# A change to a kernel

A Trainium2 kernel in Tile. Each change is traced through the code before it is run; then its result is given, and at the end why.

## The inputs

From the reference program:

~~~python
kernel_name = 'mk_metaformer_d2_conv_nhwc128_524ca1'
~~~

The reference program's inputs, by name, type and shape:

~~~text
x: float32 [4, 64, 64, 128]
L0_conv_w_qkv: float32 [128, 384]
L0_conv_w_out: float32 [128, 128]
L0_conv_b_out: float32 [128]
L0_ffn_W: float32 [128, 128]
L0_ffn_V: float32 [128, 128]
L0_ffn_gamma: float32 [128]
L0_ffn_beta: float32 [128]
L1_conv_in_proj_w: float32 [512, 128]
L1_conv_conv_w: float32 [256, 1, 3, 3]
L1_conv_conv_b: float32 [256]
L1_conv_x_proj_w: float32 [4, 40, 256]
L1_conv_dt_proj_w: float32 [4, 256, 8]
L1_conv_dt_proj_b: float32 [4, 256]
L1_conv_A_logs: float32 [1024, 16]
L1_conv_Ds: float32 [1024]
L1_conv_norm_g: float32 [256]
L1_conv_norm_b: float32 [256]
L1_conv_out_proj_w: float32 [128, 256]
L1_ffn_gate_w: float32 [64, 128]
L1_ffn_gate_b: float32 [64]
L1_ffn_weight1: float32 [64, 129, 512]
L1_ffn_weight2: float32 [64, 513, 128]
~~~

## The kernel

This version passes the check below. Parts that the changes do not touch are left out, as marked.

~~~python
from contextlib import ExitStack
import concourse.bass as bass
import concourse.tile as tile
from concourse import mybir
from concourse._compat import with_exitstack
from concourse.masks import make_identity
F32 = mybir.dt.float32
AF = mybir.ActivationFunctionType
ALU = mybir.AluOpType
AX = mybir.AxisListType
PSUM = bass.MemoryType.PSUM
DRAM = bass.MemoryType.DRAM
P = 128
B, HW, C = 4, 64, 128
L = HW * HW
CH = 512
NCH = L // CH
RPC = CH // HW
# ... lines 19 to 32 stand in the diff
    return slice(t * P, (t + 1) * P)
def backwards(ap):
    *outer, (step, n) = ap.ap
    return bass.AP(ap.tensor, ap.offset + step * (n - 1), [*outer, [-step, n]])
def layer_norm(nc, ps, work, mean_of, x, out, eps):
    n = len(x)
    mean = ps.tile([P, CH], F32, tag="mm", name="ln_mean")
    for i in range(n):
        nc.tensor.matmul(mean, mean_of, x[i], start=i == 0, stop=i == n - 1)
    centred = work.tile([P, n, CH], F32, tag="ln_c", name="ln_centred")
    for i in range(n):
        nc.vector.tensor_sub(centred[:, i, :], x[i], mean)
    square = work.tile([P, n, CH], F32, tag="ln_s", name="ln_square")
    nc.scalar.activation(square, centred, AF.Square)
    var = ps.tile([P, CH], F32, tag="mm", name="ln_var")
# ... lines 48 to 50 left out
    nc.scalar.activation(sd, var, AF.Sqrt, bias=eps)
    nc.vector.reciprocal(sd, sd)
    for i in range(n):
        nc.vector.tensor_mul(out[i], centred[:, i, :], sd)
class Norms:
    def __init__(self, nc, cst, ident, channels, banks=4):
        self.nc, self.banks = nc, banks
        self.mean_of = constant(nc, cst, 1.0 / channels, "norm_mean", (P, P))
        self.mean_at = constant(nc, cst, 0.0, "norm_mean_at", (P, NCH // 4, 32))
        self.row = cst.tile([P, NCH // 4, P], F32, name="norm_row")
        for a in range(NCH // 4):
            nc.vector.memset(self.mean_at[:, a, a : a + 1], 1.0 / channels)
            for g in range(4):
                rows = slice(32 * g, 32 * g + 32)
                at = 32 * g + a
                nc.vector.tensor_copy(
                    self.row[rows, a, :], ident[rows, at : at + 1].to_broadcast([32, P])
                )
    def begin(self, ps, bufs):
        return ps.tile([P, CH], F32, tag="norm", name="norm_var", bufs=bufs)
    def centre(self, ps, work, var, a, xs, centred):
        nc, n = self.nc, len(xs[0])
        square = work.tile([P, 4, n, CH], F32, tag="norm_s", name="norm_square")
        for g in range(4):
            mean = ps.tile([P, CH], F32, tag="mm", name="norm_mean_ps", bufs=self.banks)
            for i in range(n):
                nc.tensor.matmul(mean, self.mean_of, xs[g][i], start=i == 0, stop=i == n - 1)
            for i in range(n):
                nc.vector.tensor_sub(centred[g][i], xs[g][i], mean)
                nc.scalar.activation(square[:, g, i, :], centred[g][i], AF.Square)
        for i in range(n):
            for g in range(4):
                nc.tensor.matmul(
# ... lines 84 to 87 left out
                    stop=a == NCH // 4 - 1 and i == n - 1,
                )
    def end(self, work, var, eps):
        r = work.tile([P, CH], F32, tag="norm_r", name="norm_r")
        self.nc.scalar.activation(r, var, AF.Sqrt, bias=eps)
        self.nc.vector.reciprocal(r, r)
        return r
    def scale(self, ps, r, a, centred):
        nc = self.nc
        step = 4 if self.banks > 3 else 2
        for first in range(0, 4, step):
            each = {}
            for g in range(first, first + step):
                rows = slice(32 * g, 32 * g + 32)
                each[g] = ps.tile([P, CH], F32, tag="mm", name="norm_each", bufs=self.banks)
                nc.tensor.matmul(each[g], self.row[rows, a, :], r[rows], start=True, stop=True)
            for g in each:
                for c in centred[g]:
                    nc.vector.tensor_mul(c, c, each[g])
def constant(nc, pool, value, name, shape=(P, 1)):
    t = pool.tile(list(shape), F32, name=name, tag=name)
    nc.vector.memset(t, value)
    return t
def loaded(nc, pool, src, name):
    t = pool.tile(list(src.shape), F32, name=name, tag=name)
# ... lines 113 to 115 left out
def attention(ctx, tc, a, x1):
    nc = tc.nc
    flag = ctx.enter_context(tc.tile_pool(name="at_f", bufs=1)).tile(
# ... lines 119 to 124 left out
def attention_of_small(ctx, tc, a, x1, flag):
    nc = tc.nc
    cst = ctx.enter_context(tc.tile_pool(name="at_c", bufs=1))
    NJ = L // P
# ... lines 129 to 131 left out
    ident = cst.tile([P, P], F32, name="ident")
# ... lines 133 to 144 left out
    largest = cst.tile([P, 3, B], F32, name="largest")
    dram = ctx.enter_context(tc.tile_pool(name="at_d", bufs=1, space=DRAM))
    def centred(b, big, work, ps):
        ln = big.tile([P, L], F32, tag="ln", name=f"ln_{b}")
        var = norms.begin(ps, 1)
        for n in range(NCH // 4):
            xs = []
            for c in range(4 * n, 4 * n + 4):
                x = work.tile([P, CH], F32, tag="x", name="x", bufs=8)
                nc.sync.dma_start(x, a["x"][:, b * L + c * CH : b * L + (c + 1) * CH])
                xs.append([x])
            norms.centre(ps, work, var, n, xs, [[ln[:, chunk(4 * n + g)]] for g in range(4)])
        return ln, norms.end(work, var, eps6)
# ... lines 158 to 161 left out
        sums = work.tile([P, 2, NCH], F32, tag="sums", name="sums")
# ... lines 163 to 195 left out
    def attend(stream, work, ps):
# ... lines 197 to 201 left out
        def scores(tag, size):
# ... lines 203 to 223 left out
            at = 0
# ... lines 225 to 252 left out
                nc.vector.tensor_add(total, chunk_state["first"], w)
# ... lines 254 to 277 left out
        def projected(slot, chunk_state):
# ... lines 279 to 291 left out
        turn = 0
        while ready or to_count or to_divide or to_project or later or not state["over"]:
# ... lines 294 to 297 left out
            if counting or (to_project and ending):
                slot = ps.tile([P, 3, CH], F32, tag="sb", name="sb")
                after = []
                if counting:
                    _, chunk_state, t, total = to_count.pop(0)
# ... lines 303 to 314 left out
            for tile_done in done:
                if added(*tile_done):
                    chunk_state, t, _ = tile_done
# ... lines 318 to 325 left out
    with (
        tc.tile_pool(name="ap_b", bufs=2) as big,
        tc.tile_pool(name="ap_w", bufs=2) as work,
        tc.tile_pool(name="ap_p", bufs=2, space=PSUM) as ps,
    ):
# ... lines 331 to 339 left out
        bound = cst.tile([P, 1], F32, name="bound")
# ... lines 341 to 346 left out
    with (
        tc.tile_pool(name="aa_b", bufs=2) as big,
        tc.tile_pool(name="aa_w", bufs=2) as work,
        tc.tile_pool(name="aa_p", bufs=1, space=PSUM) as ps,
        tc.manual_schedule(),
    ):
        def load(b):
            got = []
            for name, d in zip("qkv", kept[b]):
                t = big.tile(list(d.shape), F32, tag=name, name=f"{name}_at_{b}")
                nc.sync.dma_start(t, d)
                got.append(t)
            return got
# ... lines 360 to 369 left out
def attention_of_any(ctx, tc, a, x1):
    nc = tc.nc
    cst = ctx.enter_context(tc.tile_pool(name="at_c", bufs=1))
    big = ctx.enter_context(tc.tile_pool(name="at_b", bufs=2))
    work = ctx.enter_context(tc.tile_pool(name="at_w", bufs=2))
    dram = ctx.enter_context(tc.tile_pool(name="at_d", bufs=2, space=DRAM))
    ps = ctx.enter_context(tc.tile_pool(name="at_p", bufs=2, space=PSUM))
    ident = cst.tile([P, P], F32, name="ident")
# ... lines 378 to 385 left out
    NJ = L // P
    def load(b):
        x = big.tile([P, L], F32, tag="x", name=f"x_{b}")
        nc.sync.dma_start(x, a["x"][:, b * L : (b + 1) * L])
        ln = big.tile([P, L], F32, tag="ln", name=f"ln_{b}", bufs=1)
        for c in range(NCH):
            layer_norm(nc, ps, work, mean_of, [x[:, chunk(c)]], [ln[:, chunk(c)]], eps6)
        return x, ln
# ... lines 394 to 401 left out
            sums = work.tile([P, NCH], F32, tag="sums", name="sums")
            for c in range(NCH):
                pt = ps.tile([P, CH], F32, tag="mm", name="qk_ps")
# ... lines 405 to 425 left out
            pt = ps.tile([P, 8, 2, DH], F32, tag="mm", name="v_ps")
# ... lines 427 to 436 left out
    def attend(b, p, x, q, k, v):
        part = work.tile([P, 2, NJ, NCH], F32, tag="part", name="part", bufs=1)
# ... lines 439 to 451 left out
        nc.vector.tensor_reduce(top, part, AX.X, ALU.max, negate=True)
        for i in range(2):
            pt = ps.tile([P, CH], F32, tag="mm", name="top_ps")
# ... lines 455 to 498 left out
            pt = ps.tile([P, CH], F32, tag="mm", name="o_ps")
# ... lines 500 to 523 left out
def rnn(ctx, tc, a, x1, x2):
    nc = tc.nc
    cst = ctx.enter_context(tc.tile_pool(name="rn_c", bufs=1))
    ident = cst.tile([P, P], F32, name="ident")
# ... lines 528 to 531 left out
    half = constant(nc, cst, 0.5, "half")
# ... lines 533 to 538 left out
    work = ctx.enter_context(tc.tile_pool(name="rn_w", bufs=2))
# ... lines 540 to 552 left out
    with tc.tile_pool(name="rn_p", bufs=2, space=PSUM) as ps:
        pt = ps.tile([P, CH], F32, tag="one", name="guess_ps", bufs=1)
# ... lines 555 to 557 left out
        for c in range(NCH):
            for b in range(B):
                nc.scalar.activation(
# ... lines 561 to 563 left out
                    bias=guess,
                )
            for sweep in range(SWEEPS):
                for b in range(B):
# ... lines 568 to 578 left out
                    nc.vector.tensor_reduce(
                        moved[:, c * B + b : c * B + b + 1],
                        change,
                        AX.X,
# ... lines 583 to 589 left out
        most = cst.tile([P, 1], F32, name="most")
        nc.vector.reduce_max(most, moved, axis=AX.X)
        pt = ps.tile([P, CH], F32, tag="one", name="most_ps", bufs=1)
        nc.tensor.matmul(pt[0:1, :P], most, ident, start=True, stop=True)
        far = cst.tile([1, 1], F32, name="far")
        nc.vector.reduce_max(far, pt[0:1, :P], axis=AX.X)
        flag = cst.tile([1, 1], mybir.dt.int32, name="flag")
        nc.vector.tensor_scalar(flag, far, SETTLED, None, ALU.is_gt)
    with tc.If(nc.values_load(flag) > 0):
        one_by_one(tc, ident, vt, z, y, x1, x2)
def rnn_inputs(ctx, tc, a, x1, ident, eps5, z, stats):
    nc = tc.nc
    cst = ctx.enter_context(tc.tile_pool(name="ri_c", bufs=1))
    work = ctx.enter_context(tc.tile_pool(name="ri_w", bufs=2))
    ps = ctx.enter_context(tc.tile_pool(name="ri_p", bufs=2, space=PSUM))
    norms = Norms(nc, cst, ident, C)
    w_ffn = loaded(nc, cst, a["w_ffn"], "w_ffn")
    def centred(b):
        ln = work.tile([P, L], F32, tag="ln", name="ln_o")
        var = norms.begin(ps, 2)
        for n in range(NCH // 4):
            xs = []
            for c in range(4 * n, 4 * n + 4):
                x = work.tile([P, CH], F32, tag="x", name="x_wx", bufs=8)
                nc.sync.dma_start(x, x1[b][:, chunk(c)])
                xs.append([x])
            norms.centre(ps, work, var, n, xs, [[ln[:, chunk(4 * n + g)]] for g in range(4)])
        return ln, norms.end(work, var, eps5)
    ahead = centred(0)
    for b in range(B):
        ln, r = ahead
        if b + 1 < B:
            ahead = centred(b + 1)
        for c in range(NCH):
            if c % 4 == 0:
                norms.scale(ps, r, c // 4, [[ln[:, chunk(c + g)]] for g in range(4)])
            pt = ps.tile([P, CH], F32, tag="wx", name="wx_ps")
            nc.tensor.matmul(pt, w_ffn, ln[:, chunk(c)], start=True, stop=True)
            nc.scalar.copy(z[:, b, chunk(c)], pt)
            nc.vector.bn_stats(stats[:, b * NCH + c, :], z[:, b, chunk(c)])
def one_by_one(tc, ident, vt, z, y, x1, x2):
    nc = tc.nc
    with (
        tc.tile_pool(name="ob_w", bufs=2) as work,
        tc.tile_pool(name="ob_p", bufs=3, space=PSUM) as ps,
    ):
        steps = CH // B
        seq = z.rearrange("p b t -> p t b")
        done = y.rearrange("p b t -> p t b")
        for c in range(L // steps):
            pt = ps.tile([P, steps, B], F32, tag="step", name="step")
# ... lines 641 to 656 left out
                    skip_group_check=True,
                )
                nc.scalar.activation(done[:, t + 1, :], pt[:, s, :], AF.Sigmoid)
        for b in range(B):
            for c in range(NCH):
                x = work.tile([P, CH], F32, tag="x", name="x_one")
                nc.sync.dma_start(x, x1[b][:, chunk(c)])
                nc.vector.tensor_add(x, x, y[:, b, 1 + c * CH : 1 + (c + 1) * CH])
# ... lines 665 to 670 stand in the diff
            [dram.tile([P, ND, LP], F32, tag=f"{name}{b}{o}", name=f"{name}_{b}_{o}") for o in "rc"]
            for b in range(B)
        ]
    us, ys = stored("u"), stored("y")
    gates = [
        [dram.tile([P, ND, CH], F32, tag=f"z{b}{c}", name=f"z_{b}_{c}") for c in range(NCH)]
# ... lines 677 to 683 stand in the diff
    nc = tc.nc
    cst = ctx.enter_context(tc.tile_pool(name="si_c", bufs=1))
    big = ctx.enter_context(tc.tile_pool(name="si_b", bufs=1))
    work = ctx.enter_context(tc.tile_pool(name="si_w", bufs=2))
    ps = ctx.enter_context(tc.tile_pool(name="si_p", bufs=3, space=PSUM))
    ident = cst.tile([P, P], F32, name="ident")
    make_identity(nc, ident)
    norms = Norms(nc, cst, ident, C, banks=3)
    eps6 = constant(nc, cst, 1e-6, "eps6")
    w_in = loaded(nc, cst, a["w_in"], "w_in")
    w_conv = loaded(nc, cst, a["w_conv"], "w_conv")
    zeros = constant(nc, cst, 0.0, "zeros", (P, LP - L))
# ... lines 696 to 700 left out
    for i in range(4):
        rows = slice(32 * i, 32 * i + 32)
# ... lines 703 to 708 left out
    def centred(b):
        ln = big.tile([P, L], F32, tag="ln", name=f"ln_{b}", bufs=2)
        var = norms.begin(ps, 1)
        for n in range(NCH // 4):
            xs = []
            for c in range(4 * n, 4 * n + 4):
                x = work.tile([P, CH], F32, tag="x", name="x", bufs=6)
                nc.sync.dma_start(x, x2[b][:, chunk(c)])
                xs.append([x])
            yield
            yield
            norms.centre(ps, work, var, n, xs, [[ln[:, chunk(4 * n + g)]] for g in range(4)])
            yield
            yield
        centres[b] = ln, norms.end(work, var, eps6)
    def projected(b):
        ln, r = centres[b]
        xin = xins[b] = big.tile([P, ND, L], F32, tag="xin", name=f"xin_{b}", bufs=2)
        for c in range(NCH):
            if c % 4 == 0:
                norms.scale(ps, r, c // 4, [[ln[:, chunk(c + g)]] for g in range(4)])
            z = work.tile([P, ND, CH], F32, tag="z", name="z")
            for h in range(2 * ND):
                pt = ps.tile([P, CH], F32, tag="mm", name="in_ps")
# ... lines 733 to 736 left out
                    nc.vector.tensor_copy(xin[:, h, chunk(c)], pt)
                else:
                    nc.scalar.activation(z[:, h - ND, :], pt, AF.Silu)
            nc.sync.dma_start(gates[b][c], z)
            yield
    def convolved(b):
        for h in range(ND):
# ... lines 744 to 750 stand in the diff
                    pt = ps.tile([P, 4, CH], F32, tag="conv", name="conv_ps", bufs=1)
                    pt = [pt[:, r, :] for r in range(4)]
                for n, (dy, dx) in enumerate(taps):
                    left, right = max(0, -dx), min(HW, HW - dx)
                    for i in range(4):
                        first = (c0 + i) * RPC
                        top, end = max(first, -dy), min(first + RPC, HW - dy)
                        for r in range(4):
                            rows = slice(32 * r, 32 * r + 32)
                            to = pt[r][32 * i : 32 * i + 32, :].rearrange("p (h w) -> p h w", w=HW)
                            nc.tensor.matmul(
                                to[:, top - first : end - first, left:right],
                                diag[rows, h, 3 * (dy + 1) + dx + 1, :],
                                image[rows, top + dy : end + dy, left + dx : right + dx],
                                start=n == 0,
                                stop=n == len(taps) - 1,
                            )
                for r in range(4):
                    for i in range(4):
                        rows = slice(32 * i, 32 * i + 32)
                        nc.scalar.activation(
                            u[32 * r : 32 * r + 32, chunk(c0 + i)],
                            pt[r][rows, :],
                            AF.Silu,
                            bias=b_conv[rows, h, r : r + 1],
                        )
                yield
            by_columns = big.tile([P, L], F32, tag="uc", name=f"uc_{b}", bufs=2)
            nc.gpsimd.tensor_copy(
                by_columns.rearrange("p (w h) -> p w h", w=HW),
                u.rearrange("p (h w) -> p w h", w=HW),
            )
            for o, t in enumerate((u, by_columns)):
# ... lines 784 to 798 stand in the diff
        for other in others:
# ... lines 800 to 818 stand in the diff
    ident32 = cst.tile([P, 32], F32, name="ident32")
    fold = cst.tile([P, HALF], F32, name="fold")
    for i in range(4):
        rows = slice(32 * i, 32 * i + 32)
        nc.vector.tensor_copy(ident32[rows], ident[rows, rows])
    for i in range(2):
        rows = slice(HALF * i, HALF * i + HALF)
        nc.vector.tensor_copy(fold[rows], ident[rows, rows])
    w_x = loaded(nc, cst, a["w_x"], "w_x")
    w_dt = cst.tile([P, K, P], F32, name="w_dt")
    one = cst.tile([P, 1], F32, name="one")
    nc.vector.reduce_sum(one, ident[:, R : R + 1 + DT_ROWS[1] : DT_ROWS[1]], axis=AX.X)
    for h, row in enumerate(DT_ROWS):
# ... lines 832 to 834 left out
    nc.scalar.activation(na, na, AF.Exp)
    nc.vector.tensor_scalar_mul(na, na, -1.0)
    skip = cst.tile([P, ND], F32, name="skip")
    nc.vector.reduce_sum(skip, ds.rearrange("p k h -> p h k"), axis=AX.X)
    skips = cst.tile([P, ND, HALF], F32, name="skips")
    for h in range(ND):
        nc.vector.tensor_scalar_mul(skips[:, h], fold, skip[:, h : h + 1])
    decays = cst.tile([P, RINGS[0] * 2 * LANE + 1], F32, name="decays")
    nc.vector.memset(decays, 0.0)
    states = cst.tile([P, RINGS[1] * 2 * LANE], F32, name="states")
# ... lines 845 to 850 stand in the diff
        n = slots[id(ring)]
        if n % (3 * NB) == 0:
            return (t.pair[0].g % (n // NB) * NB + t.nth) * 2 * LANE
        return t.p % n * 2 * LANE
    def window_of(ring, rows, g, n, at, other):
        places = [slot_of(ring, g.tiles[g.v.blocks.index(i)]) + g.h * LANE for i in range(NB)]
        first = ring[rows, places[0] + n * (T + 1) + at :]
        of = bass.AP(
            ring.tensor, first.offset, [first.ap[0], [places[1] - places[0], NB], [1, T]]
# ... lines 860 to 888 stand in the diff
            nc.tensor.matmul(
# ... lines 890 to 896 stand in the diff
            v.c_rows.rearrange("i n t -> n i t"),
            xd[64 : 64 + N].rearrange("n (i t) -> n i t", i=NB),
# ... lines 899 to 933 stand in the diff
            part = b_rows[32 : 32 + N, i].rearrange("n i t -> n (i t)")
# ... lines 935 to 941 stand in the diff
                b_ps[:, i : i + 2]
                .rearrange("p s (n o) -> p (s n) o", o=1)
# ... lines 944 to 972 stand in the diff
            self.v, self.h, self.q, self.g = v, h, q, g
            self.start = NB * g + g % 2
            self.tiles = []
        def decay(self, n):
            v = self.v
            at = 4 * self.q + n
            scale = na[:, v.k, self.h, at : at + 1]
            to, dt = window_of(decays, slice(0, P), self, n, 1, v.dt[:, self.h])
            nc.scalar.activation(to, dt, AF.Exp, scale=scale)
    class Tile:
        def __init__(self, p, pair, nth):
            self.p, self.pair, self.nth = p, pair, nth
            self.v, self.q = pair[0].v, pair[0].q
            self.block = self.v.blocks[nth]
            self.c_at = p % C_RING * 4 * T
        def load(self):
            nc.sync.dma_start(
                c_ring[:, self.c_at : self.c_at + 4 * T],
                self.v.c_rows[self.block, 4 * self.q : 4 * self.q + 4, :]
                .rearrange("(o n) t -> o (n t)", o=1)
                .to_broadcast([P, 4 * T]),
            )
        def fill(self):
            self.db = ps.tile([P, 2 * CH], F32, tag="db", name="db")
# ... lines 997 to 1008 stand in the diff
                        v.dtu[rows, h, s, :],
                        b[rows, s, 4 * self.q : 4 * self.q + 4, :],
                        start=True,
                        stop=True,
                    )
                if y is not None:
                    rows = slice(32 * idle, 32 * idle + 32)
                    nc.tensor.matmul(
                        y[:, idle // 2, :P], zeros[rows], zeros[rows], start=False, stop=False
                    )
# ... lines 1019 to 1035 stand in the diff
                order(self.slot(states)),
                order(self.slot(decays, 1 if self.v.back else 0)),
                order(self.db[:, SKIP:][:, : 2 * LANE]),
                0.0,
                ALU.mult,
                ALU.add,
            )
        def carry_out(self):
            if self.nth == NB - 1:
                nc.scalar.copy(self.carry(), self.edge(self.slot(states), self.v.outof))
        def times_c(self):
            first = c_ring[:, self.c_at :]
            c = bass.AP(
                c_ring.tensor, first.offset, [first.ap[0], [0, ND], [T, 4], [1, T]]
            )
            h, to = (
                self.slot(ring).rearrange("p (l n t) -> p l n t", n=4, t=T + 1)[
                    :, :, :, self.v.data
                ]
                for ring in (states, products)
            )
            nc.gpsimd.tensor_mul(to, h, c)
    summed = [None]
    def sum_of(pair, n):
        v, q = pair[0].v, pair[0].q
        if q == 0 and n == 0:
            v.y = ps.tile([P, 2, CH], F32, tag="y", name="y", bufs=1)
            summed.append(v.y)
        for r in range(2):
            rows = slice(HALF * r, HALF * r + HALF)
            for h, g in enumerate(pair):
                y = v.y[HALF * h : HALF * h + HALF, r, :W]
                begins = q == 0 and n == 0
                ends = q == Q - 1 and n == 3
                of, to = window_of(products, rows, g, n, v.data.start, y)
                nc.tensor.matmul(to, ident[rows, rows], of, start=begins, stop=ends)
# ... lines 1072 to 1116 stand in the diff
        def projections(p):
            nth, turn = divmod(p + BEFORE, TILES)
            if turn == 0 and nth < len(todo):
                v = todo[nth]
                v.steps, v.starts = project(v), nth * TILES
                v.goes_on = next(v.steps)
                running.append(v)
            for v in list(running):
                while v.goes_on is not None and p - v.starts >= v.goes_on:
                    v.goes_on = next(v.steps, None)
# ... lines 1127 to 1164 stand in the diff
            w, turn = divmod(p - 25, TILES)
            if turn == 0 and w in range(len(todo)):
                finish(todo[w])
        for p in range(-BEFORE, max(at) + 12):
            finished(p)
            if p + 1 in at:
                at[p + 1].fill()
                at[p + 1].carry_in()
            if p - 1 in at:
                at[p - 1].carry_out()
            if p in at:
                at[p].scan()
# ... lines 1177 to 1187 stand in the diff
    cst = ctx.enter_context(tc.tile_pool(name="so_c", bufs=1))
    work = ctx.enter_context(tc.tile_pool(name="so_w", bufs=2))
    ps = ctx.enter_context(tc.tile_pool(name="so_p", bufs=4, space=PSUM))
    ident = cst.tile([P, P], F32, name="ident")
    make_identity(nc, ident)
    norms = Norms(nc, cst, ident, D)
    eps5 = constant(nc, cst, 1e-5, "eps5")
    norm = loaded(nc, cst, a["norm"], "norm")
    w_out = loaded(nc, cst, a["w_out"], "w_out")
    def centred(b):
        by_columns = work.tile([P, ND, L], F32, tag="yc", name=f"yc_{b}", bufs=1)
        nc.sync.dma_start(by_columns, ys[b][1][:, :, :L])
        other = by_columns.rearrange("p d (w h) -> p d h w", w=HW)
        t = work.tile([P, ND, L], F32, tag="t", name=f"ln_y_{b}")
        var = norms.begin(ps, 2)
        for n in range(NCH // 4):
            yn = []
            for c in range(4 * n, 4 * n + 4):
                y = work.tile([P, ND, CH], F32, tag="y", name="y", bufs=5)
                nc.sync.dma_start(y, ys[b][0][:, :, chunk(c)])
                for h in range(ND):
                    rows = y[:, h].rearrange("p (h w) -> p h w", w=HW)
                    nc.vector.tensor_add(rows, rows, other[:, h, c * RPC : (c + 1) * RPC, :])
                yn.append([y[:, h] for h in range(ND)])
            norms.centre(
                ps,
                work,
                var,
                n,
                yn,
                [[t[:, h, chunk(4 * n + g)] for h in range(ND)] for g in range(4)],
            )
        return t, norms.end(work, var, eps5)
    ahead = centred(0)
    for b in range(B):
        ln, r = ahead
        if b + 1 < B:
            ahead = centred(b + 1)
        for c in range(NCH):
            t = ln[:, :, chunk(c)]
            if c % 4 == 0:
                norms.scale(
# ... lines 1230 to 1233 left out
            for h in range(ND):
                nc.scalar.activation(
# ... lines 1236 to 1238 left out
                    scale=norm[:, 0, h : h + 1],
                    bias=norm[:, 1, h : h + 1],
# ... lines 1241 to 1252 left out
def experts(ctx, tc, a, x3, out):
    nc = tc.nc
    cst = ctx.enter_context(tc.tile_pool(name="ex_c", bufs=1))
    big = ctx.enter_context(tc.tile_pool(name="ex_b", bufs=1))
    work = ctx.enter_context(tc.tile_pool(name="ex_w", bufs=2))
    ps = ctx.enter_context(tc.tile_pool(name="ex_p", bufs=4, space=PSUM))
    dram = ctx.enter_context(tc.tile_pool(name="ex_d", bufs=1, space=DRAM))
    ident = cst.tile([P, P], F32, name="ident")
    make_identity(nc, ident)
    norms = Norms(nc, cst, ident, C)
    eps5 = constant(nc, cst, 1e-5, "eps5")
# ... lines 1264 to 1267 left out
    short = ctx.enter_context(ExitStack())
    passing = short.enter_context(tc.tile_pool(name="ex_s", bufs=1))
# ... lines 1270 to 1272 left out
    for pair in range(B // 2):
# ... lines 1274 to 1293 left out
                pt = ps.tile([P, CH], F32, tag="mm", name="gate_ps")
# ... lines 1295 to 1298 left out
        nc.scalar.activation(logits, logits, AF.Exp, bias=t[:, 0:1], accum_out=t[:, 1:2])
# ... lines 1300 to 1315 left out
                pl = ps.tile([P, 4, P], F32, tag="mm", name="ln_t_ps")
# ... lines 1317 to 1331 left out
    G, AHEAD = 4, 6
# ... lines 1333 to 1336 left out
    def load(n):
        if n >= 2 * SETS:
            return
        s, layer = order_of_use[n]
        w = fetched.tile([P, G, HID], F32, tag="weights", name="weights")
        nc.sync.dma_start(w, a[f"w{layer + 1}"][:, G * s : G * s + G, :])
        weights[layer * SETS + s] = w
# ... lines 1344 to 1351 left out
        pt = ps.tile([P, HID], F32, tag="mm", name="h_ps")
# ... lines 1353 to 1363 left out
    def turned(s, h):
        pt = ps.tile([P, NHC, G, 32], F32, tag="mm", name="h_t_ps")
# ... lines 1366 to 1370 left out
        bias = b1[:, :, G * s : G * s + G].rearrange("p n (g o) -> p n g o", o=1)
# ... lines 1372 to 1400 left out
    for pair in range(B // 2):
# ... lines 1402 to 1408 left out
    for pair in range(B // 2):
# ... lines 1410 to 1413 left out
                po = ps.tile([P, CH], F32, tag="mm", name="scatter_ps")
# ... lines 1415 to 1423 left out
def model(tc, a, out):
    with tc.tile_pool(name="between", bufs=1, space=DRAM) as pool:
        def images(name):
# ... lines 1427 to 1434 left out
def laid_out(i):
# ... lines 1436 to 1439 left out
    def each_head(w):
        pair = heads_of(w)
# ... lines 1442 to 1448 left out
        for row in DT_ROWS:
            out[:, row : row + R] = w[:, :R]
        return out
    def turned(w):
# ... lines 1453 to 1507 left out
~~~

## The check

Each version is built for the chip and then run in the instruction-level simulator with its race detector on. The run must end, and the outputs must be finite and agree with the reference within bounds. A version can fail by a data race, a semaphore race, a deadlock, NaN or inf, wrong values, a read of memory that it has not written, or a refusal by the build. The simulator fills memory that was never written with NaN and refuses most reads of bytes that still belong to an earlier tile. Tile gives a tile its slot at its first write; tiles of one tag take their slots in the order in which the code first writes them, while other ready work may be reordered; a deadlock over slots is found when the kernel is built. The race detector takes semaphore waits and drains, with what follows from them, as order. Queue order serves between TensorE's matmuls and transposes, except in the row-tile case below; on another engine it does not order a compute instruction's write after an earlier compute instruction's read, whatever the distance. It also counts as data races, when nothing orders them, two engines on one PSUM bank and 32-partition quadrant, reads included; two matmuls from different row tiles of one tiling mode into one bank and quadrant; and two Pool instructions in which different Q7 cores both read or both write the same 16 partitions, the cores being counted from each operand's start partition. A wait on an engine's compute instruction covers its earlier compute instructions. Most reads of SBUF or PSUM bytes last written under another tensor's name are refused, padding included.

## Change 1, to the kernel above

~~~diff
--- before.py
+++ after.py
@@ -19,14 +19,16 @@
 HEADS, DH = 4, 32
 D, N, R, K = 256, 16, 8, 4
 ND = D // P
-NB, BLOCK = 4, 114
+NB, BLOCK = 4, 125
 DT_ROWS = 0, 96
-LP = -(-L // (NB * BLOCK)) * NB * BLOCK
+LP = -(-L // BLOCK) * BLOCK
 E, HID, TOPK = 64, 512, 8
 NHC = HID // P
 SWEEPS = 10
 SETTLED = 2.0**-19
 HIGH_SCORE = 64.0
+MOST = 20.0
+MOST_EXP = 4.0e8
 def chunk(c):
     return slice(c * CH, (c + 1) * CH)
 def tokens(t):
@@ -665,6 +667,7 @@
                 nc.sync.dma_start(x2[b][:, chunk(c)], x)
 @with_exitstack
 def selective_scan(ctx, tc, a, x2, x3):
+    nc = tc.nc
     dram = ctx.enter_context(tc.tile_pool(name="ss_d", bufs=1, space=DRAM))
     def stored(name):
         return [
@@ -677,7 +680,12 @@
         for b in range(B)
     ]
     scan_inputs(tc, a, x2, us, gates)
-    scans(tc, a, us, ys)
+    flag = ctx.enter_context(tc.tile_pool(name="ss_f", bufs=1)).tile(
+        [1, 1], mybir.dt.int32, name="flag"
+    )
+    scans(tc, a, us, ys, flag)
+    with tc.If(nc.values_load(flag) > 0):
+        scans(tc, a, us, ys, None)
     scan_outputs(tc, a, x2, ys, gates, x3)
 @with_exitstack
 def scan_inputs(ctx, tc, a, x2, us, gates):
@@ -744,7 +752,7 @@
             u = big.tile([P, L], F32, tag="u", name=f"u_{b}", bufs=2)
             image = xins[b][:, h, :].rearrange("p (h w) -> p h w", w=HW)
             for c0 in range(0, NCH, 4):
-                if b == B - 1 and c0:
+                if b == images[-1] and c0:
                     pt = [ps.tile([P, CH], F32, tag="mm", name="conv_ps") for _ in range(3)]
                     pt.append(ps.tile([P, CH], F32, tag="norm", name="conv_ps", bufs=1))
                 else:
@@ -784,15 +792,16 @@
                 nc.sync.dma_start(us[b][o][:, h, :L], t)
                 nc.sync.dma_start(us[b][o][:, h, L:], zeros)
     centres, xins = {}, {}
-    for _ in centred(0):
+    images = list(range(B))[::-1]
+    for _ in centred(images[0]):
         pass
-    for b in range(-1, B):
+    for nth in range(-1, B):
         others = [
-            step(n)
-            for step, n in ((projected, b + 1), (centred, b + 2))
+            step(images[n])
+            for step, n in ((projected, nth + 1), (centred, nth + 2))
             if n < B
         ]
-        for _ in convolved(b) if b >= 0 else range(ND * NCH // 4):
+        for _ in convolved(images[nth]) if nth >= 0 else range(ND * NCH // 4):
             for _ in range(2):
                 for other in others:
                     next(other, None)
@@ -800,19 +809,21 @@
             for _ in other:
                 pass
 @with_exitstack
-def scans(ctx, tc, a, us, ys):
+def scans(ctx, tc, a, us, ys, flag):
     nc = tc.nc
     cst = ctx.enter_context(tc.tile_pool(name="sc_c", bufs=1))
     work = ctx.enter_context(tc.tile_pool(name="sc_w", bufs=2))
     dram = ctx.enter_context(tc.tile_pool(name="sc_d", bufs=4, space=DRAM))
     ps = ctx.enter_context(tc.tile_pool(name="sc_p", bufs=2, space=PSUM))
     T, W, NS, Q = BLOCK, NB * BLOCK, 4, N // 4
-    NW = LP // W
+    JB = LP // T
+    NW = B * JB // NB
+    assert NW * NB == B * JB
     TILES = Q * NB
     HALF = P // 2
     LANE = 4 * (T + 1)
     RINGS = 12, 4, 12
-    C_RING = 9
+    C_RING = 8
     SKIP = CH - LANE
     ident = cst.tile([P, P], F32, name="ident")
     make_identity(nc, ident)
@@ -845,6 +856,11 @@
     products = cst.tile([P, RINGS[2] * 2 * LANE], F32, name="products")
     slots = {id(ring): n for ring, n in zip((decays, states, products), RINGS)}
     zeros = constant(nc, cst, 0.0, "zeros", (P, P))
+    carries = cst.tile([P, ND, Q, 4], F32, name="carries")
+    if flag is None:
+        most = constant(nc, cst, MOST, "most")
+    else:
+        largest = cst.tile([P, K * NW], F32, name="largest")
     c_ring = cst.tile([P, C_RING * 4 * T], F32, name="c_ring")
     mm = ps.tile([P, ND, CH], F32, tag="mm", name="mm", bufs=1)
     def slot_of(ring, t):
@@ -860,29 +876,43 @@
         )
         return of, other.rearrange("p (i t) -> p i t", i=NB)
     class Window:
-        def __init__(self, b, k, w):
-            self.b, self.k, self.w = b, k, w
-            self.tokens = slice(w * W, w * W + W)
+        def __init__(self, k, w):
+            self.k = k
             self.back = k >= 2
-            self.first = w == (NW - 1 if self.back else 0)
             self.blocks = list(range(NB))[:: -1 if self.back else 1]
+            begin = JB - 1 if self.back else 0
+            self.begins = [i for i in range(NB) if (w * NB + i) % JB == begin]
+            self.pieces = []
+            for b in range(B):
+                first, end = max(w * W, b * LP), min(w * W + W, (b + 1) * LP)
+                if first < end:
+                    self.pieces.append(
+                        (b, slice(first - b * LP, end - b * LP), slice(first - w * W, end - w * W))
+                    )
             self.data = slice(0, T) if self.back else slice(1, 1 + T)
             self.into = T if self.back else 0
             self.outof = 0 if self.back else T
         def order(self, ap):
             return backwards(ap) if self.back else ap
-    quarters = [0, 32, 64, T - 32]
-    def split(of, to):
-        of = of.rearrange("p (i t) -> p i t", t=T)
-        return (
-            (of[:, :, :96].rearrange("p i (s t) -> p s i t", t=32), to[:, :3]),
-            (of[:, :, T - 32 :], to[:, 3]),
-        )
+    STEP = (T - 32) // (NS - 1)
+    assert STEP * (NS - 1) + 32 == T <= 32 * NS
+    def quartered(of, to, turned):
+        for half in range(2) if turned else (None,):
+            i = NB if half is None else NB // 2
+            yield (
+                to if half is None else to[:, :, 2 * half : 2 * half + 2],
+                bass.AP(
+                    of.tensor,
+                    of.offset + (0 if half is None else (2 - 2 * half) * T),
+                    [of.ap[0], [STEP, NS], [T, i], [1, 32]],
+                ),
+            )
     def project(v):
         k = v.k
         yield -BEFORE
-        v.u = work.tile([P, ND, W], F32, tag="u", name="u", bufs=3)
-        nc.sync.dma_start(v.u, us[v.b][k % 2][:, :, v.tokens])
+        v.u = work.tile([P, ND, W], F32, tag="u", name="u")
+        for b, of, to in v.pieces:
+            nc.sync.dma_start(v.u[:, :, to], us[b][k % 2][:, :, of])
         x_ps = mm[:, 0]
         for h, turn in enumerate((-33, -31)):
             yield turn
@@ -890,7 +920,7 @@
                 x_ps[:, :W], w_x[:, h, k, :], v.u[:, h, :], start=h == 0, stop=h == ND - 1
             )
         yield -30
-        xd = work.tile([P, W], F32, tag="xd", name="xd", bufs=2)
+        xd = work.tile([P, W], F32, tag="xd", name="xd", bufs=1)
         nc.scalar.activation(xd, x_ps[:, :W], AF.Identity, bias=one)
         v.c_rows = dram.tile([NB, N, T], F32, tag="c", name="c_rows")
         nc.sync.dma_start(
@@ -899,35 +929,39 @@
         )
         yield -29
         b_rows = work.tile([32 + N, NS, NB, 32], F32, tag="b_rows", name="b_rows", bufs=1)
-        for of, to in split(xd[32 : 32 + N], b_rows[32:]):
+        for to, of in quartered(xd[32 : 32 + N], b_rows[32:], False):
             nc.scalar.copy(to, of)
-        yield -27
+        yield -23
         pts = mm[:, :, :W]
         for h, row in enumerate(DT_ROWS):
             rows = slice(row, row + R + 1)
             nc.tensor.matmul(pts[:, h], w_dt[rows, k, :], xd[rows], start=True, stop=True)
-        yield -26
+        yield -22
         e = work.tile([P, ND, W], F32, tag="e", name="e", bufs=1)
-        nc.scalar.activation(e, pts, AF.Abs)
-        yield -25
-        v.dt = work.tile([P, ND, W], F32, tag="dt", name="dt", bufs=3)
-        nc.scalar.activation(v.dt, pts, AF.Relu)
-        yield -24
         if v is todo[0]:
             nc.scalar.preload_act_table_set("natural_log_exp_and_others")
-        nc.scalar.activation(e, e, AF.Exp, scale=-1.0)
-        yield -22
-        log_dtu = work.tile([P, ND * NS * P], F32, tag="log", name="log_dtu", bufs=1)
-        log = log_dtu[:, : ND * W].rearrange("p (h t) -> p h t", h=ND)
-        nc.scalar.activation(log, e, AF.Copy, scale=-0.5, bias=1.0)
+        if flag is None:
+            nc.scalar.activation(e, pts, AF.Relu, scale=-1.0, bias=most)
+            nc.scalar.activation(e, e, AF.Exp, scale=-1.0, bias=most)
+        else:
+            nth = todo.index(v)
+            nc.scalar.activation(e, pts, AF.Exp, accum_out=largest[:, nth : nth + 1])
+        low = work.tile([P, ND * NS * P], F32, tag="low", name="low", bufs=1)
+        bound = low[:, : ND * W].rearrange("p (h t) -> p h t", h=ND)
+        nc.scalar.activation(bound, e, AF.Copy, scale=-0.5, bias=1.0)
         yield -21
+        nc.gpsimd.tensor_mul(bound, bound, e)
+        if flag is None:
+            for h in range(ND):
+                nc.vector.tensor_max(bound[:, h], pts[:, h], bound[:, h])
         nc.scalar.activation(pts, e, AF.Ln, bias=1.0)
-        nc.gpsimd.tensor_mul(log, log, e)
-        for h, turn in enumerate((-19, -18)):
+        yield -18
+        v.dt = work.tile([P, ND, W], F32, tag="dt", name="dt")
+        for h, turn in enumerate((-18, -17)):
             yield turn
-            nc.vector.tensor_max(log[:, h], pts[:, h], log[:, h])
-        yield -17
-        nc.gpsimd.tensor_add(v.dt, v.dt, log)
+            nc.vector.tensor_max(v.dt[:, h], pts[:, h], bound[:, h])
+        dtu = work.tile([P, ND, W], F32, tag="e", name="dtu", bufs=1)
+        nc.gpsimd.tensor_mul(dtu, v.dt, v.u)
         yield -15
         b_ps = mm[:, 1, : NS * N].rearrange("p (s n) -> p s n", s=NS)
         for i in range(NS):
@@ -935,7 +969,8 @@
             nc.tensor.transpose(b_ps[:, i, :], part, ident[32 : 32 + N, 32 : 32 + N])
         yield -14
         v.b_diag = work.tile([P, NS, N, 32], F32, tag="b_diag", name="b_diag")
-        for i, turn in ((0, -14), (2, -13)):
+        quarters = work.tile([P, ND, NS, NB, 32], F32, tag="low", name="quarters", bufs=1)
+        for turn, i in ((-14, 0), (-13, 2)):
             yield turn
             nc.vector.tensor_mul(
                 v.b_diag[:, i : i + 2].rearrange("p s n t -> p (s n) t"),
@@ -944,29 +979,22 @@
                 .to_broadcast([P, 2 * N, 32]),
                 ident32.rearrange("p (o t) -> p o t", o=1).to_broadcast([P, 2 * N, 32]),
             )
+            h = i // 2
+            for to, of in quartered(dtu[:, h], quarters[:, h], h):
+                nc.scalar.copy(to, of)
         yield -12
         v.b_other = work.tile([P, NS, N, 32], F32, tag="b_other", name="b_other")
         for r in range(2):
             to, of = (slice(HALF * x, HALF * x + HALF) for x in (r, 1 - r))
             nc.sync.dma_start(v.b_other[to], v.b_diag[of])
-        dtu = log_dtu.rearrange("p (s x t) -> p s x t", s=NS, t=32)
-        dt, u = (of.rearrange("p h t -> p (h t)") for of in (v.dt, v.u))
-        for (x, to), (y, _) in zip(split(dt, dtu), split(u, dtu)):
-            nc.gpsimd.tensor_mul(to, x, y)
-        yield -7
+        yield -11
         v.dtu = work.tile([P, ND, NS, P], F32, tag="dtu_t", name="dtu_t")
         turned = mm.rearrange("p h (s d) -> p h s d", s=NS)
-        for i in range(NS):
-            halves = dtu[:, i].rearrange("p x t -> p (x t)")
-            nc.tensor.transpose(turned[:, 0, i, :], halves[:, :P], ident)
-        for i in range(NS):
-            halves = dtu[:, i].rearrange("p x t -> p (x t)")
-            for r in range(2):
-                to, of = (slice(HALF * x, HALF * x + HALF) for x in (r, 1 - r))
-                nc.tensor.matmul(
-                    turned[to, 1, i, :], halves[:, P:][:, of], ident, start=True, stop=True
-                )
-        yield -5
+        for h in range(ND):
+            for i in range(NS):
+                part = quarters[:, h, i].rearrange("p i t -> p (i t)")
+                nc.tensor.transpose(turned[:, h, i, :], part, ident)
+        yield -10
         nc.scalar.copy(v.dtu, turned)
     class Group:
         def __init__(self, v, h, q, g):
@@ -997,12 +1025,12 @@
             y = summed[-1]
             idle = 2 if self.block % 2 else 1
             v = self.v
-            for s, quarter in enumerate(quarters):
+            for s in range(NS):
                 for h in range(ND):
                     first = 32 * ((self.block + 2 * h) % 4)
                     rows = slice(first, first + 32)
                     bank = self.db[:, SKIP + h * LANE :][:, :LANE]
-                    at = v.data.start + quarter
+                    at = v.data.start + STEP * s
                     b = v.b_other if h else v.b_diag
                     nc.tensor.matmul(
                         bank.rearrange("p (n t) -> p n t", n=4)[:, :, at : at + 32],
@@ -1019,17 +1047,18 @@
         def edge(self, of, at):
             return of[:, : 2 * LANE].rearrange("p (h n t) -> p h n t", h=ND, t=T + 1)[:, :, :, at]
         def carry(self):
-            return self.v.carry[:, :, self.q, :]
+            return carries[:, :, self.q, :]
         def slot(self, ring, shift=0):
             at = slot_of(ring, self) + shift
             return ring[:, at : at + 2 * LANE]
         def carry_in(self):
-            if not self.nth:
-                begin(self.v)
-            nc.scalar.copy(
-                self.edge(self.db[:, SKIP:], self.v.into),
-                self.edge(at[self.p - 2].slot(states), self.v.outof) if self.nth else self.carry(),
-            )
+            if self.block in self.v.begins:
+                before = zeros[:, : 4 * ND].rearrange("p (h n) -> p h n", h=ND)
+            elif self.nth:
+                before = self.edge(at[self.p - 2].slot(states), self.v.outof)
+            else:
+                before = self.carry()
+            nc.scalar.copy(self.edge(self.db[:, SKIP:], self.v.into), before)
         def scan(self):
             order = self.v.order
             nc.vector.tensor_tensor_scan(
@@ -1072,45 +1101,36 @@
         if n == 3:
             summed.append(v.y if q < Q - 1 else None)
     def add_other(v):
-        if v.k == 1:
+        if v.k == 3:
             return
         for r in range(2):
             rows = slice(HALF * r, HALF * r + HALF)
             for h in range(ND):
                 nc.tensor.matmul(
                     v.y[HALF * h : HALF * h + HALF, r, :W],
-                    ident[rows, rows] if v.k else skips[rows, h, :],
-                    (v.other if v.k else v.u)[rows, h, :],
+                    skips[rows, h, :] if v.back else ident[rows, rows],
+                    v.other[rows, h, :],
                     start=False,
                     stop=False,
                 )
     def finish(v):
-        v.sum = work.tile([P, ND, W], F32, tag="sum", name="sum")
+        v.sum = work.tile([P, ND, W], F32, tag="sum", name="sum", bufs=1)
         nc.scalar.copy(v.sum, v.y[:, :, :W])
-        nc.sync.dma_start(ys[v.b][v.k % 2][:, :, v.tokens], v.sum)
+        for b, of, to in v.pieces:
+            nc.sync.dma_start(ys[b][v.k % 2][:, :, of], v.sum[:, :, to])
     todo, pairs, at = [], [], {}
-    for b in range(B):
-        for k in range(K):
-            for w in list(range(NW))[:: -1 if k >= 2 else 1]:
-                v = Window(b, k, w)
-                todo.append(v)
-                for q in range(Q):
-                    pair = [Group(v, h, q, len(pairs)) for h in range(ND)]
-                    pairs.append(pair)
-                    for nth in range(NB):
-                        t = Tile(pair[0].start + 2 * nth, pair, nth)
-                        at[t.p] = t
-                        for g in pair:
-                            g.tiles.append(t)
-    def begin(v):
-        if hasattr(v, "carry"):
-            return
-        before = todo[todo.index(v) - 1]
-        if v.first:
-            v.carry = work.tile([P, ND, Q, 4], F32, tag="carry", name="carry")
-            nc.vector.memset(v.carry, 0.0)
-        else:
-            v.carry = before.carry
+    for k in (2, 3, 0, 1):
+        for w in list(range(NW))[:: -1 if k >= 2 else 1]:
+            v = Window(k, w)
+            todo.append(v)
+            for q in range(Q):
+                pair = [Group(v, h, q, len(pairs)) for h in range(ND)]
+                pairs.append(pair)
+                for nth in range(NB):
+                    t = Tile(pair[0].start + 2 * nth, pair, nth)
+                    at[t.p] = t
+                    for g in pair:
+                        g.tiles.append(t)
     BEFORE = 35
     with tc.manual_schedule():
         running = []
@@ -1127,38 +1147,47 @@
                 if v.goes_on is None:
                     running.remove(v)
         def decay(p):
-            for g, turns in exponentials.get(p % (2 * NB), ()):
-                g += p // (2 * NB) * 2
+            for g, which in exponentials.get(p % TILES, ()):
+                g += p // TILES * Q
                 if g in range(len(pairs)):
-                    for n in turns:
+                    for n in which:
                         pairs[g][n // 4].decay(n % 4)
         exponentials = {
             4: [(2, (0, 1, 2))],
             5: [(2, (3, 4, 5))],
             6: [(2, (6, 7))],
             7: [(3, (0, 1))],
-            0: [(1, (2, 3))],
-            1: [(1, (4, 5))],
-            2: [(1, (6,))],
-            3: [(1, (7,))],
+            8: [(3, (2, 3, 4))],
+            9: [(3, (5, 6, 7))],
+            12: [(4, (0, 1, 2))],
+            13: [(4, (3, 4, 5))],
+            14: [(4, (6, 7))],
+            15: [(5, (0, 1))],
+            0: [(1, (2, 3, 4))],
+            1: [(1, (5, 6, 7))],
         }
         def before(p):
-            v = todo[(p + 4) // TILES] if (p + 4) % TILES == 0 and (p + 4) // TILES in range(len(todo)) else None
-            if v is not None and v.back:
-                v.other = work.tile([P, ND, W], F32, tag="sum", name="other")
-                of = ys[v.b][v.k % 2][:, :, v.tokens]
+            w, turn = divmod(p - 13, TILES)
+            if turn or w not in range(len(todo)) or todo[w].k == 3:
+                return
+            v = todo[w]
+            v.other = work.tile([P, ND, W], F32, tag="sum", name="other", bufs=1)
+            for b, of, to in v.pieces:
+                if v.back:
+                    nc.sync.dma_start(v.other[:, :, to], us[b][v.k % 2][:, :, of])
+                    continue
                 for h in range(ND):
                     for r in range(2):
                         nc.sync.dma_start(
-                            v.other[HALF * r : HALF * r + HALF, h, :],
-                            of[HALF * h : HALF * h + HALF, r, :],
+                            v.other[HALF * r : HALF * r + HALF, h, to],
+                            ys[b][v.k % 2][HALF * h : HALF * h + HALF, r, of],
                         )
         def sums(p):
             g, turn = divmod(p - 10, NB)
             for g, n in ((g, 0), (g, 1)) if turn == 0 else ((g, 2), (g, 3)) if turn == 2 else ():
                 if g in range(len(pairs)):
                     sum_of(pairs[g], n)
-            w, turn = divmod(p - 13, TILES)
+            w, turn = divmod(p - 23, TILES)
             if turn == 0 and w in range(len(todo)):
                 add_other(todo[w])
         def finished(p):
@@ -1177,11 +1206,18 @@
             sums(p)
             if p in at:
                 at[p].times_c()
-            if p + 6 in at:
-                at[p + 6].load()
+            if p + 5 in at:
+                at[p + 5].load()
             before(p)
             decay(p)
             projections(p)
+    if flag is not None:
+        high = cst.tile([P, 1], F32, name="high")
+        nc.vector.reduce_max(high, largest, axis=AX.X)
+        nc.tensor.matmul(mm[0:1, 0, :P], high, ident, start=True, stop=True)
+        far = cst.tile([1, 1], F32, name="far")
+        nc.vector.reduce_max(far, mm[0:1, 0, :P], axis=AX.X)
+        nc.vector.tensor_scalar(flag, far, MOST_EXP, None, ALU.is_gt)
 @with_exitstack
 def scan_outputs(ctx, tc, a, x2, ys, gates, x3):
     nc = tc.nc
~~~

### Trace

1. Hunks in order.
- `BLOCK` 125: T=125, W=500, LP=4125, LANE=504, SKIP=8; `MOST`, `MOST_EXP`.
- `selective_scan`: `nc`, int32 `flag`, second `scans` under `tc.If`.
- `scan_inputs`: images taken 3,2,1,0.
- `scans`: JB=33, NW=33, `C_RING` 8; tiles `carries`, `most`, `largest`.
- `Window`: `begins`, `pieces`; `split` becomes `quartered`, STEP=31.
- `project`: `u` and `dt` at bufs 2, `xd` at 1; new softplus; `dtu` on tag `e`, `quarters` on tag `low`; new turns on `mm`; 8 transposes.
- `fill`: columns `STEP * s`. `carry_in`: zeros, neighbour or `carries`.
- `add_other`, `finish`, `before`: tag `sum` at bufs 1; k order 2,3,0,1.
- `exponentials` over 16 turns; `load` at p+5; flag tail on `mm[0:1, 0, :P]`.

2. Shapes. 31·3+32=125≤128 and 33·4=4·33, so both asserts hold. `db` lanes are 8..512 and 512..1016, one bank each. The last fill column is 1+93+32=126=T+1. Quarters overlap by one column, and each `start=True` matmul overwrites it with the same token's value. W=500 fits a bank.

3. Pieces and resets. w=0: image 0, 0..500. w=8 covers 4000..4500: image 0 4000..4125 to 0..125, image 1 0..375 to 125..500, together all of `v.u`. w=32 ends at 16500=4·4125. Forward w=8: 33%33=0 gives `begins=[1]`. Backward w=8: `begins=[0]`, image 0's last block, scanned last and carried to w=7. Is `carries` read unwritten? The first window is k=2, w=32, block 3: 131%33=32, so `before = zeros[...]`. The same holds at k=3, and w=0, block 0 resets k=0 and k=1. Otherwise `carry_out` of a q falls at start+7 and the next `carry_in` of that q at start+15, so the write comes first. The 29 padding tokens come from `zeros` in `us`, making dt·u zero there.

4. `quartered`. For h=1, half 0 puts source blocks 2,3 at positions 0,1 and half 1 puts blocks 0,1 at 2,3. After the transpose block j lies on rows 32·((j+2)%4), which is `first = 32 * ((self.block + 2 * h) % 4)`; `b_other` has the same half swap. The highest source element is 93+375+31=499. ScalarE copies SBUF to SBUF with three free dims, and all of `quarters` is written. The removed swap matmuls ordered only `turned`, which the transposes now write whole before the copy.

5. `mm` across two windows, 16 turns apart, in the older window's turns. `pts` −23 (both banks), Exp −22, Ln into `pts` −21, `tensor_max` on bank 0 at −18, on bank 1 at −17. Does the next window's `x_ps` overwrite bank 0 early? Its matmuls fall at −17 and −15, its `xd` read at −14, all after −18. `b_ps` holds bank 1 from −15 to −13, so its transposes clear no bits of the open bank 0 group. `turned` takes both banks at −11, is copied at −10, and the next `pts` comes at −7. No live ranges cross. All are accesses of one tile by different engines, for which Tile emits the waits per bank. The two `pts` row tiles (0, 96) go to different banks.

6. Slots, first write against the last reader of the previous holder.
- `e`: e −22, read until −21; `dtu` −17, read −14, −13; next e −6.
- `low`: −22, read until −17; `quarters` −14, read −11; next −6.
- `xd`: −30, read until −23; next −14. `b_rows`: −29, read −15; next −13.
- `u` (2): read until −17, since `add_other` now reads `v.other`; reused at −3.
- `dt` (2): last decay at +9; reused at 32−18=14.
- `b_diag` (2): last fill at p=18, reused at 32−14=18, and `fill` precedes `projections` in that turn. `b_other` is reused at 20, `dtu_t` at 22.
- `sum` (1): `other` 13, read 23; `sum` 25 and its DMA; next `other` 29.
Every release stands earlier in program order than the write needing it, which leaves no cycle.

7. Decay ring, three groups deep. Groups 4w..4w+3 start at 0, 5, 8, 13 and end at 6, 11, 14, 19. The table writes them at −4..−2, −1..1, 4..6, 7..9, all eight n each, before their first scans. At p=−4, −4//16·4+4=0; at p=−1, 5−4=1. The overwriters three groups later begin at 7, 12, 15, 20, each one turn after the last scan of the slot. `c_ring`: `load` of p+5 lands on the slot of p−3, whose `times_c` is past.

8. Output sums. `v.y` begins at 16w+10, group q=3 sums at 22 and 24, `add_other` at 23 accumulates with `start=False` onto written columns, `finish` reads at 25, the next `y` begins at 26. The loop runs to 16w+30 for the last window. k=2 adds the skip term once, with `us[b][0]` in natural layout against `skips[rows, h, :]`; k=3 adds nothing. k=0 and k=1 read `ys[b][0]` and `ys[b][1]` through the half swap; k=2 and k=3 wrote every window of them at least 33 windows earlier, padding included. Each result is stored in the layout `finish` used before.

9. Values. With e=exp(x), dt=max(ln(1+e), e(1−e/2)); the second term never exceeds the first in exact arithmetic, so dt is softplus. Inf needs x above about 88; the inputs are not printed. `largest` has 132 columns and `todo` 132 windows, so `reduce_max` reads only written columns. GpSimd operands `bound`, `e`, `dtu`, `v.dt`, `v.u` are SBUF from partition 0; each `tensor_max` has one PSUM input. In the fallback the extra `tensor_max` reads `pts` before Ln overwrites it, and relu(20−x) then exp(20−·) gives exp(min(x,20)).

10. Space. PSUM: `db` 4, `mm` 2, `y` 2, eight banks as before. SBUF bytes per partition: decays 48388, states 16128, products 48384, c_ring 16000, unchanged constants about 8576, carries 128, largest 528: 138132. Work: u 8000, xd 2000, b_rows 2048, e 4000, low 4096, dt 8000, b_diag 16384, b_other 16384, dtu_t 8192, sum 4000: 73104. Total 211236, under the about 208 KiB that the Trainium skill's "SBUF — State Buffer" gives as usable. The passing version sums the same way to 128036+83840=211876, so the total falls by 640, more than `flag`, `high` and `far` add. Lines 832 to 834 are left out and unchanged. The first call's pools close before the second opens.

11. `scan_inputs`. `images` is bound before any generator runs. Image 0 is centred and convolved last, so `b == images[-1]` takes the `norm` slot only after the final `norms.end`. Whether `tc.manual_schedule()` is accepted inside `tc.If` is something the Trainium skill does not say.

12. Weighing. No step led to a fault. The riskiest access is the next window's `x_ps` matmul into bank 0 at −17, closed by `for h, turn in enumerate((-18, -17))` reading bank 0 first. Next is `sum` at one buffer, closed by the turns 13, 23, 25, 29. The residual risks are a build refusal over the second `scans` or the narrow SBUF margin. The version is expected to pass.

Verdict before the run: it passes the check (chance of passing: 80 in 100).

### Result

The version passed the check.

## Why change 1 passed

A near version failed with a data race:

~~~text
PsumBankConflict: PSUM bank conflict (core 0): PE WRITE(db_53728) and the earlier PE WRITE(db_53728) both use PSUM bank 2, partitions 0-31, and nothing orders them: the earlier instruction is PE instruction #12027 and engine PE is only synchronized with PE instructions through #12022. PSUM collision: two Tensor Engine matmuls from different row tiles (stationary operands at SBUF partitions 96 and 32, tiling mode 32x128) write the same PSUM bank quadrant (partitions 0-127 and 0-127) without ordering. The PE array runs different row tiles of one tiling mode concurrently; on trn2 this is NRT error 1004 (PSUM_COLLISION) at 4 or more fp32 columns per matmul and silently wrong sums at 1-2 columns. [cut]
~~~

From that version to this one (the hunks that bear on the fault; 8 others are left out):

~~~diff
--- before.py
+++ after.py
@@ -895,21 +895,15 @@
         def order(self, ap):
             return backwards(ap) if self.back else ap
-    quarters = [0, 32, 64, T - 32]
-    def row_group(block, s):
-        return (block + s // 2 * 2) % 4
-    def quartered(to, of, count):
-        yield (
-            to[:, :2],
-            bass.AP(of.tensor, of.offset, [of.ap[0], [32, 2], [T, count * NB], [1, 32]]),
-        )
-        to = to.rearrange("p s (h i l) t -> p s h i (l t)", h=count, l=2)
-        for half in range(2):
-            at = (2 - 2 * half) * T + quarters[2]
+    STEP = (T - 32) // (NS - 1)
+    assert STEP * (NS - 1) + 32 == T <= 32 * NS
+    def quartered(of, to, turned):
+        for half in range(2) if turned else (None,):
+            i = NB if half is None else NB // 2
             yield (
-                to[:, 2:, :, half].rearrange("p s h (l t) -> p s h l t", l=2),
+                to if half is None else to[:, :, 2 * half : 2 * half + 2],
                 bass.AP(
                     of.tensor,
-                    of.offset + at,
-                    [of.ap[0], [quarters[3] - quarters[2], 2], [W, count], [T, 2], [1, 32]],
+                    of.offset + (0 if half is None else (2 - 2 * half) * T),
+                    [of.ap[0], [STEP, NS], [T, i], [1, 32]],
                 ),
             )
@@ -988,13 +980,19 @@
                 ident32.rearrange("p (o t) -> p o t", o=1).to_broadcast([P, 2 * N, 32]),
             )
-            for to, of in these:
+            h = i // 2
+            for to, of in quartered(dtu[:, h], quarters[:, h], h):
                 nc.scalar.copy(to, of)
+        yield -12
+        v.b_other = work.tile([P, NS, N, 32], F32, tag="b_other", name="b_other")
+        for r in range(2):
+            to, of = (slice(HALF * x, HALF * x + HALF) for x in (r, 1 - r))
+            nc.sync.dma_start(v.b_other[to], v.b_diag[of])
         yield -11
         v.dtu = work.tile([P, ND, NS, P], F32, tag="dtu_t", name="dtu_t")
         turned = mm.rearrange("p h (s d) -> p h s d", s=NS)
-        for i in range(NS):
-            halves = dtu_q[:, i].rearrange("p x t -> p (x t)")
-            for h in range(ND):
-                nc.tensor.transpose(turned[:, h, i, :], halves[:, h * P : (h + 1) * P], ident)
+        for h in range(ND):
+            for i in range(NS):
+                part = quarters[:, h, i].rearrange("p i t -> p (i t)")
+                nc.tensor.transpose(turned[:, h, i, :], part, ident)
         yield -10
         nc.scalar.copy(v.dtu, turned)
@@ -1028,15 +1026,15 @@
             idle = 2 if self.block % 2 else 1
             v = self.v
-            for step in range(NS):
+            for s in range(NS):
                 for h in range(ND):
-                    s = (step + 2 * h) % NS
-                    first = 32 * row_group(self.block, s)
+                    first = 32 * ((self.block + 2 * h) % 4)
                     rows = slice(first, first + 32)
                     bank = self.db[:, SKIP + h * LANE :][:, :LANE]
-                    at = v.data.start + quarters[s]
+                    at = v.data.start + STEP * s
+                    b = v.b_other if h else v.b_diag
                     nc.tensor.matmul(
                         bank.rearrange("p (n t) -> p n t", n=4)[:, :, at : at + 32],
                         v.dtu[rows, h, s, :],
-                        v.b_diag[rows, s, 4 * self.q : 4 * self.q + 4, :],
+                        b[rows, s, 4 * self.q : 4 * self.q + 4, :],
                         start=True,
                         stop=True,
~~~

The weakest place is `fill`, where eight K=32 matmuls from two row tiles write `db` with only queue order between them, each over all 128 output partitions. The message gives the rule, and the Trainium skill's "PSUM — Partial Sum Buffer" agrees: different row tiles of one tiling mode must not write one bank and quadrant unordered. Queue order does not cover that pair.

Here `first = 32 * ((self.block + 2 * h) % 4)` does not depend on `s`. With `SKIP` 8 and `LANE` 504, lane 0 spans columns 8..512 and lane 1 spans 512..1016. Each bank of a `db` tile therefore gets one row tile for all four `s`. `b = v.b_other if h else v.b_diag` and the half swap in `quartered` place the operands on those rows. The `first` and `b` lines also protected the kernel before the change.

The near version had no `b_other` and used `first = 32 * row_group(self.block, s)`, which moves by two row groups between `s` 1 and 2 while the bank follows `h`. For block 1, lane 0 is written from partition 32 at `step` 0 and 1, then from partition 96 at `step` 2 and 3. This matches the message's partitions 96 and 32 on `db_53728`; #12027 is likely such a fill of an odd block.

On a chip. No chip run of this version is shown, and a pass in the simulator leaves that open.

The trace in hindsight. The forecast was right, but no step tested the deciding risk. Steps 2 and 4 held its parts, one bank per lane and the `first` line, without joining them into one row tile per bank; step 12 ranked `x_ps` riskiest instead. Step 5 is false in "All are accesses of one tile by different engines": Exp and Ln are both ScalarE, and `x_ps`, `pts`, `b_ps` and `turned` are all written by TensorE. Step 10's 8576 rested on left-out lines; its sums recount correctly. Step 9's "Inf needs x above about 88" holds for `e` but not for `bound`: e(1−e/2) overflows to −inf from x near 45. The result settles that the SBUF total and `tc.manual_schedule()` inside `tc.If` both build. Whether the fallback `scans` executed is not shown.

To carry over. When a change alters the loop or operand layout of row-tiled matmuls into a PSUM tile, list for each bank the start partitions of the stationary operands. More than one start partition in one tiling mode on the same bank and quadrant needs a wait or an explicit drain; queue order does not serve.
